# A change to a kernel

A Trainium2 kernel in raw Bass. Each change is traced through the code before it is run; then its result is given, and at the end why.

## The inputs

From the reference program:

~~~python
kernel_name = 'mk_early_fusion_d1_tok_img2048_r4_1f2298'
~~~

The reference program's inputs, by name, type and shape:

~~~text
x: float32 [8, 256, 64, 2]
txt: float32 [8, 128, 512]
L0_tok_log_dt: float32 [256]
L0_tok_log_w_real: float32 [256, 64]
L0_tok_w_imag: float32 [256, 64]
L0_attn_W_to_kv: float32 [128, 512]
L0_attn_W_compress: float32 [64, 128]
L0_attn_ln_gamma: float32 [64]
L0_attn_ln_beta: float32 [64]
L0_attn_W_q_comp: float32 [64, 64]
L0_attn_W_kv_comp: float32 [128, 64]
L0_attn_W_comp2lat: float32 [128, 64]
L0_attn_W_out_res: float32 [512, 128]
L0_attn_b_out_res: float32 [512]
L0_ffn_gate_weight: float32 [8, 512]
L0_ffn_gate_w: float32 [8, 352, 512]
L0_ffn_up_w: float32 [8, 352, 512]
L0_ffn_down_w: float32 [8, 512, 352]
L0_ffn_sh_gate_w: float32 [704, 512]
L0_ffn_sh_up_w: float32 [704, 512]
L0_ffn_sh_down_w: float32 [512, 704]
~~~

## The kernel

This version passes the check below. Parts that the changes do not touch are left out, as marked.

~~~python
from contextlib import ExitStack
import concourse.bass as bass
import numpy as np
from concourse import mybir
F32 = mybir.dt.float32
I32 = mybir.dt.int32
U32 = mybir.dt.uint32
F16 = mybir.dt.float16
ALU = mybir.AluOpType
ACT = mybir.ActivationFunctionType
AX = mybir.AxisListType
P = 128
B, H, N, D = 8, 256, 64, 512
TXT = 128
S = H + TXT
TB = S // P
NT = B * TB
ROWS = B * S
DC = 64
E, EG = 8, 4
F = 352
KC = D // P
FCH = [(0, P), (P, P), (2 * P, F - 2 * P)]
BLK = 2 * KC * F + len(FCH) * D
NSH = 2
NB = NSH + E
SLOT_TILES = (2 * ROWS + E * (P - 1)) // P
HALF = N
PW, AW = 64, 8
HC = 32
NCHUNK = H // HC
LN_EPS = 1e-5
SCALE = DC**-0.5
# ... lines 34 to 36 left out
WORK = 8784
TABLE_TURNS = 8
X_SCALE = 2.0**11
W_SCALE = 2.0**8
# ... lines 41 to 43 left out
PIECES = 8
PIECE = BLK // PIECES
MCH = 11
GCH, UCH = 6, 5
SHARED_PIECES = MCH + GCH
SP_COLS = 512
# ... lines 50 to 55 stand in the diff
        assert len(set(self.names)) == len(self.names)
    def at(self, name, i=0):
        n = self.names.index(name) + 1
        if not self.looped:
            return n
        return (i + 1) * len(self.names) + n
    def last(self, i=0):
# ... lines 63 to 65 left out
    def now(self, name):
        assert self.names[self.done % len(self.names)] == name, (name, self.names[self.done % len(self.names)])
# ... lines 68 to 70 left out
    cols, at = {}, 0
# ... lines 72 to 77 left out
LATE, NLATE = columns([
# ... lines 79 to 99 left out
def rope_table():
    dim = np.arange(0, DC, 2, dtype=np.float32) / np.float32(DC)
    inv = np.float32(1.0) / np.power(np.float32(10000.0), dim, dtype=np.float32)
# ... lines 103 to 117 left out
def build(nc, a):
    with ExitStack() as ctx:
        def sb(name, shape, dt=F32):
            return ctx.enter_context(nc.sbuf_tensor(name, shape, dt))
        def sem(name):
            return ctx.enter_context(nc.semaphore(name))
        def steps(name, names, looped=False):
            return Steps(sem(name), names, looped)
        big = sb("big", [P, NB * BLK])
        work = sb("work", [P, WORK])
        early = sb("early", [P, NEARLY])
        late = sb("late", [P, NLATE])
        gate_T = sb("gate_T", [P, KC * E])
        PS = ctx.enter_context(nc.psum_tensor("PS", [P, 8, 512], F32))
        def cut(tile, at, *dims):
            n = int(np.prod(dims))
            v = tile[:, at:at + n]
            if len(dims) == 1:
                return v
            names = "abcd"[:len(dims)]
            return v.rearrange(f"p ({' '.join(names)}) -> p {' '.join(names)}", **dict(zip(names, dims)))
# ... lines 139 to 146 left out
        Q = H * AW
# ... lines 148 to 156 left out
        MAG_B, CR, CI = cut(big, 0, Q), cut(big, 3 * Q, Q), cut(big, R2 + 9 * Q, Q)
        MAG_ZW = PS.rearrange("p b x -> p (b x)")
# ... lines 159 to 178 left out
        def htile(i, w):
            return htok[:, slot_of(i, w), :]
# ... lines 181 to 203 left out
        BASE, RHOB = cut(work, 12 * H, 3 * H), cut(work, 16 * H, 3 * H)
# ... lines 205 to 230 left out
        def tok_scalar(act):
# ... lines 232 to 236 left out
            for j in range(AW):
                last = act.activation(by_8(MAG_ZW)[:, :, j], RHOB[:, 0:2 * H], ACT.Exp, scale=float(j))
# ... lines 239 to 243 left out
            act.wait_ge(set_v.sem, set_v.at("fw"))
            for g in GROUPS:
                for j in range(AW):
                    out = by_8(TURN[:, g * Q:(g + 1) * Q])[:, :, j]
                    if g == 2:
                        last = act.activation(out, R, ACT.Identity, scale=float(j), bias=ec("phase"))
                    else:
                        last = act.activation(out, (RZ, RW)[g], ACT.Copy, scale=float(j))
                last.then_inc(set_a.now(f"t{g}"), 1)
            for g in GROUPS:
                part = slice(g * Q, (g + 1) * Q)
# ... lines 255 to 259 left out
            for j in range(AW):
                last = act.activation(by_8(MAG_B)[:, :, j], RHO, ACT.Exp, scale=float(j))
# ... lines 262 to 342 left out
        def tok_vector(dve):
            v = nc.vector
            def own():
                dve.wait_ge(set_v.sem, set_v.last())
# ... lines 347 to 411 left out
            v.tensor_tensor(X2, TH, X2, ALU.subtract).then_inc(set_v.now("t2"), 1)
            own()
            v.tensor_tensor(X2, X2, X1, ALU.subtract).then_inc(set_v.now("er"), 1)
            v.scalar_tensor_tensor(X3, SH, 2.0, CH, ALU.mult, ALU.mult).then_inc(set_v.now("t3"), 1)
# ... lines 416 to 418 left out
            v.tensor_tensor(X1, X3, WI, ALU.mult).then_inc(set_v.now("p1"), 1)
# ... lines 420 to 438 left out
            for g in GROUPS:
                part = slice(g * Q, (g + 1) * Q)
# ... lines 441 to 457 left out
            for g in range(2):
                part = slice(g * Q, (g + 1) * Q)
# ... lines 460 to 513 left out
        SHARED0 = SHARED_BLOCK * BLK
# ... lines 515 to 522 left out
        CN = alloc(PAIRS, 3, 2 * DC)
# ... lines 524 to 536 left out
        def small(*dims):
            at = st_at[0]
            st_at[0] += int(np.prod(dims))
            return cut(work, at, *dims)
        ST, MV, RS, VT, CVAR, CRS = small(NT, 6), small(NT, 2), small(NT), small(NT), small(NT), small(NT)
        NMAX, NMS, SUM, RSUM = small(2, 3), small(2, 3), small(2, 3), small(2, 3)
# ... lines 543 to 548 left out
        M01, TMAX = small(2, NT), small(NT)
        M0, M1 = M01[:, 0, :], M01[:, 1, :]
        TOT, INCL = small(E, NT), small(E, NT)
        NTILE, TINCL, BASE = small(E), small(E), small(E)
        SL, SLT, TOKV = small(2, NT), small(2, NT), small(2, NT)
        ident16 = small(P // 2).bitcast(F16)
        EXPT, EOFF = small(SLOT_TILES), small(SLOT_TILES).bitcast(I32)
        SLOTS = small(SLOT_TILES, 2)
        G_NUM = [small(2).bitcast(U32) for _ in range(2)]
        S_NUM = [small(2).bitcast(U32) for _ in range(2)]
        GATE16 = small(KC * E).bitcast(F16)
        AMX, ARC = small(2), small(2)
# ... lines 561 to 575 stand in the diff
        XT_SH = [x_turned(work, ro_at), x_turned(big, XT1_AT)]
        look_at = R2 + D + -(R2 + D) % 8
        XT_LOOK = [x_turned(big, look_at + u * 3 * D) for u in range(2)]
        assert (SHARED_BLOCK + 3) * BLK <= look_at and look_at + 6 * D <= (SHARED_BLOCK + 4) * BLK
        A_HIGH, A_LOW = (cut(work, ro_at + 3 * D + k * GCH * S // 2, GCH * S // 2).bitcast(F16).rearrange("p (m x) -> p m x", m=GCH) for k in range(2))
        SG_SH = [cut(work, ro_at + 3 * D + GCH * S, S), cut(work, x_at + PIECE, S)]
        assert ro_at + 3 * D + GCH * S + S <= st_at[0] and PIECE + S <= 2 * D
# ... lines 583 to 590 stand in the diff
        M_AT = 0
        ROW_IS = [cut(big, M_AT + u * NCOL * P, NCOL, P) for u in range(2)]
# ... lines 593 to 602 stand in the diff
        cm_a = steps("cm_a", ["cn0", "cn1", "wo", "cn2", "cn3"])
        SPREAD = ["d", "d2", "ve", "vo", "eps"]
        LN_PAIRS = ((0, 1), (1, 2), (2, PAIRS))
        ln_v = steps("ln_v", [x for g, (p0, p1) in enumerate(LN_PAIRS) for x in (
            [f"st{p}_{w}" for p in range(p0, p1) for w in W6] + [f"{x}_{g}" for x in SPREAD + ["sq", "cv"]]
            + [f"vc{p}" for p in range(p0, p1)] + [f"chn_{g}"])])
# ... lines 609 to 612 left out
        at_a = steps("at_a", [f"{x}{i}" for i in range(PAIRS) for x in (
            ["chT", "vs"] + [f"exp{bt}{t}_" for bt in range(2) for t in (1, 2, 0)] + ["pt0_", "pt1_", "oT"])])
# ... lines 615 to 623 left out
        lg_x, lg_high, lg_low, lg_logit, lg_read = (sem(f"lg_{n}") for n in ("x", "high", "low", "logit", "read"))
        ff_p, ff_silu, ff_mul, ff_hi, ff_lo, ff_add = (sem(f"ff_{n}") for n in ("p", "silu", "mul", "hi", "lo", "add"))
# ... lines 626 to 649 left out
        def out_weights(pe):
            pe.wait_ge(set_g.sem, set_g.at("wsum"))
            pe.wait_ge(tr_a.sem, tr_a.at(f"bank{2 * B - 1}"))
            pe.matmul(PS[:, 7, :], pc("lat_2"), pc("out_res_T"), start=True, stop=True).then_inc(cm_p.now("wo"), 1)
        def copy_turned(act, k):
            act.wait_ge(tr_p.sem, tr_p.at(f"bank{k}"))
            act.activation(tr_out(k), tr_in(k), ACT.Copy).then_inc(tr_a.now(f"bank{k}"), 1)
        def copy_compressed(act, p):
            act.wait_ge(cm_p.sem, cm_p.at(f"c{p}"))
            for half in range(2):
                bank = PS[:, C_BANK[p] + half, 0:3 * DC]
                act.activation(CN[:, p, half, :], bank[:, 0:2 * DC], ACT.Copy)
                last = act.activation(CN[:, p, 2, half * DC:(half + 1) * DC], bank[:, 2 * DC:3 * DC], ACT.Copy)
            last.then_inc(cm_a.now(f"cn{p}"), 1)
# ... lines 664 to 671 left out
        def own_ln():
            nc.vector.wait_ge(ln_v.sem, ln_v.last())
        def first_stats(p, w):
            nc.vector.bn_stats(ST[:, p * 6 + w, :], htile(p, w)).then_inc(ln_v.now(f"st{p}_{w}"), 1)
        def spread(g, t0, t1):
# ... lines 677 to 680 left out
            v.tensor_tensor(r, ST[:, at, 1], ST[:, at, 4], ALU.subtract).then_inc(did("d"), 1)
# ... lines 682 to 691 left out
        def squares(dve, g, p0, p1):
            v, at = nc.vector, slice(p0 * 6, p1 * 6)
            cn, sq = cn_groups(p0, p1), CSQ[:, 0:6 * (p1 - p0), :]
            dve.wait_ge(cm_a.sem, cm_a.at(f"cn{p1 - 1}"))
            v.tensor_tensor(sq, cn, cn, ALU.mult).then_inc(ln_v.now(f"sq_{g}"), 1)
            own_ln()
            v.tensor_reduce(CVAR[:, at], sq, AX.X, ALU.add).then_inc(ln_v.now(f"cv_{g}"), 1)
# ... lines 699 to 703 left out
        def scale_c(dve, g, p0, p1):
# ... lines 705 to 707 left out
            nc.vector.tensor_tensor(cn, cn, CRS[:, at].unsqueeze(2).broadcast_to([P, (p1 - p0) * 6, DC]), ALU.mult).then_inc(
# ... lines 709 to 721 left out
        def c_scale(pool, g, p0, p1):
            at = slice(p0 * 6, p1 * 6)
            pool.wait_ge(ln_v.sem, ln_v.at(f"vc{p1 - 1}"))
            pool.tensor_tensor(CRS[:, at], CVAR[:, at], lc("minus_half")[:, at], ALU.pow).then_inc(ln_g.now(f"crs_{g}"), 1)
        def bias(pool, p):
            for w in W6:
                pool.wait_ge(ln_v.sem, ln_v.at(f"st{p}_{w}"))
                pool.tensor_tensor(htile(p, w), htile(p, w), pc("bias"), ALU.add).then_inc(ln_g.now(f"hb{p}_{w}"), 1)
        def gpsimd_prologue(pool):
            pool.wait_ge(tr_p.sem, tr_p.at("bank0"))
            pool.wait_ge(s_late, 16)
            pool.tensor_copy(ident16, ident).then_inc(s_id16, 1)
            pool.wait_ge(s_gate, 16)
            high, low = GATE16[:, 0:KC * E], GATE16[:, KC * E:2 * KC * E]
            pool.tensor_tensor(gate_T[:], gate_T[:], lc("w_scale").broadcast_to([P, KC * E]), ALU.mult).then_inc(s_gate16, 1)
            pool.wait_ge(s_gate16, 1)
            pool.tensor_copy(high, gate_T[:]).then_inc(s_gate16, 1)
            pool.wait_ge(s_gate16, 2)
            pool.tensor_tensor(low, gate_T[:], high, ALU.subtract).then_inc(s_gate16, 1)
            pool.memset(WO, 0.0).then_inc(s_zero, 1)
            pool.wait_ge(s_zero, 1)
            pool.dma_start(x2_d[ROWS:ROWS + P, :], WO.bitcast(F16)).then_inc(s_padz, 16)
            pool.dma_start(out_d[ROWS:ROWS + P, :], WO).then_inc(s_padz, 16)
            c_scale(pool, 0, 0, 1)
            bias(pool, 0)
            pool.wait_ge(s_padz, 32)
            pool.sem_inc(s_pad, 1)
        LATE_BLOCKS = (1, 4, 6, 5, 7, 0, 8)
        SPLITS = SHARED_PIECES + PIECES * len(LATE_BLOCKS)
        FIRST_OF = {block: SHARED_PIECES + PIECES * k for k, block in enumerate(LATE_BLOCKS)}
        def piece_of(q):
            return LATE_BLOCKS[(q - SHARED_PIECES) // PIECES], (q - SHARED_PIECES) % PIECES
        def expert_of(block):
            return block if block < SHARED_BLOCK else block - NSH
        def piece_in(q):
            if q < SHARED_PIECES:
                return a["shared"][:, q * SP_COLS:(q + 1) * SP_COLS]
            block, k = piece_of(q)
            return a["weights"][expert_of(block)][:, k * PIECE:(k + 1) * PIECE]
        def piece_out(q, part):
            if q < SHARED_PIECES:
                at = 2 * SHARED0 + (part * SHARED_PIECES + q) * SP_COLS
                return WEIGHTS16[:, at:at + SP_COLS]
            block, k = piece_of(q)
            at = (2 * block + part) * BLK + k * PIECE
            return WEIGHTS16[:, at:at + PIECE]
# ... lines 768 to 774 stand in the diff
            if q in ON_POOL:
                eng.wait_ge(sp_low_g, ON_POOL.index(q) + 1)
            else:
                eng.wait_ge(sp_low_v, q + 1 - sum(k < q for k in ON_POOL))
        def lows_done(eng):
            eng.wait_ge(sp_low_v, SPLITS - len(ON_POOL))
            eng.wait_ge(sp_low_g, len(ON_POOL))
        PLACES = [place(q) for q in range(SPLITS)]
        def ahead(q):
            return next(k for k in (1, 2, 3) if k == 3 or PLACES[q] in PLACES[q - k - 1:q])
        def stage(q):
            if q < SHARED_PIECES:
                return STAGE_SHARED[PLACES[q]][:, 0:SP_COLS]
            return STAGE_LATE[PLACES[q]]
        def load_piece(act, q):
            if q < 2:
                act.wait_ge(nm_square, MCH - q)
            earlier = [k for k in range(q) if PLACES[k] == PLACES[q]]
            if earlier:
                low_done(act, earlier[-1])
            if SHARED_PIECES <= q < SHARED_PIECES + 4:
# ... lines 796 to 801 stand in the diff
            if q == 0:
                act.wait_ge(tok_v.sem, tok_v.at("P1_2"))
            if q == FIRST_OF[4]:
                act.wait_ge(at_p.sem, at_p.at(f"out5_{PAIRS - 1}"))
                act.wait_ge(os_v.sem, os_v.at(f"st5_{PAIRS - 1}"))
                act.wait_ge(ln_g.sem, ln_g.at(f"hb{PAIRS - 1}_5"))
            if q == FIRST_OF[6]:
                for b in range(2):
                    act.wait_ge(s_out[b], 3 * 16)
            if q == FIRST_OF[5]:
                act.wait_ge(lg_logit, 7)
            if q == FIRST_OF[7]:
                for b in range(2, 4):
                    act.wait_ge(s_out[b], 3 * 16)
            if q == FIRST_OF[0]:
                for u in range(3):
                    act.wait_ge(s_x2[u], B * 16)
                act.wait_ge(ro_v.sem, ro_v.at("slot_tok"))
            if q == FIRST_OF[8]:
                for b in range(4, 7):
                    act.wait_ge(s_out[b], 3 * 16)
            act.activation(piece_out(q, 0), stage(q), ACT.Copy, scale=W_SCALE).then_inc(sp_high, 1)
            if q in ON_POOL:
                act.wait_ge(sp_high, q + 1)
                act.activation(stage(q), stage(q), ACT.Copy, scale=W_SCALE).then_inc(sp_scaled, 1)
        def split_low(dve, q):
# ... lines 828 to 832 left out
            nc.vector.scalar_tensor_tensor(piece_out(q, 1), stage(q), W_SCALE, piece_out(q, 0), ALU.mult, ALU.subtract).then_inc(sp_low_v, 1)
        def split_low_g(pool, q):
            pool.wait_ge(sp_scaled, ON_POOL.index(q) + 1)
            pool.tensor_tensor(piece_out(q, 1), stage(q), piece_out(q, 0), ALU.subtract).then_inc(sp_low_g, 1)
        def norms(pe):
            pe.wait_ge(nm_square, MCH)
            pe.wait_ge(wb_a.sem, wb_a.at("wb"))
            pe.matmul(PS[:, 7, 0:MCH], lc("ones"), NORM, start=True, stop=True).then_inc(nb_p, 1)
        def bound(dve):
            v = nc.vector
            def own():
                dve.wait_ge(nb_v.sem, nb_v.last())
# ... lines 845 to 847 left out
            v.tensor_reduce(m(0), gate, AX.X, ALU.max).then_inc(nb_v.now("gmax"), 1)
            up = PS[:, 7, 1:MCH]
            v.tensor_reduce(m(2), up, AX.X, ALU.max).then_inc(nb_v.now("umax"), 1)
# ... lines 851 to 854 left out
        def bound_scales(dve):
            v, m = nc.vector, lambda k: NB_MAX[:, k:k + 1]
            dve.wait_ge(nb_g.sem, nb_g.at("root"))
            v.tensor_scalar(KSC, m(5), TOP / D / (X_SCALE * W_SCALE), None, ALU.mult).then_inc(nb_v.now("ksc"), 1)
            v.scalar_tensor_tensor(OSC, m(4), D / TOP / W_SCALE, m(5), ALU.mult, ALU.mult).then_inc(nb_v.now("osc"), 1)
# ... lines 860 to 862 left out
        def moments(dve, i, h):
# ... lines 864 to 870 left out
            dve.wait_ge(xm_v.sem, xm_v.last())
# ... lines 872 to 876 left out
        def norm_row(dve, t):
# ... lines 878 to 882 left out
            nc.vector.tensor_scalar(RX[t % 3], htile(i, w), MV[:, t, 0:1], RS[:, t:t + 1], ALU.subtract, ALU.mult).then_inc(lg_x, 1)
        def row_high(act, t):
# ... lines 885 to 887 left out
            act.activation(XS[t % 3][:, 0:D], RX[t % 3], ACT.Copy).then_inc(lg_high, 1)
# ... lines 889 to 893 left out
        def passes(pe, out, a_high, a_low, b_high, b_low, start, stop):
            pe.matmul(out, a_high, b_high, start=start, stop=False)
            pe.matmul(out, a_high, b_low, start=False, stop=False)
            return pe.matmul(out, a_low, b_high, start=False, stop=stop)
# ... lines 898 to 915 left out
        def ffn_tensor(pe, n0, n1):
            for n in range(n0, n1):
# ... lines 918 to 924 left out
                if u < MCH:
                    for c in range(KC):
                        at = 2 * SHARED0 + (u * KC + c) * P
                        high, low = (WEIGHTS16[:, at + part * NSH * BLK:at + part * NSH * BLK + P] for part in range(2))
# ... lines 929 to 945 left out
        def ffn_scalar(act, n0, n1):
            for n in range(n0, n1):
                b, u = divmod(n, SH_UNITS)
                if u in GATE_UNITS:
# ... lines 950 to 958 left out
                    act.activation(SG_SH[g % 2][rows_of(m), :], PS[0:P // 2 if m == HALF_M else P, bank_of(n), 0:S], ACT.Silu,
                                   scale=1 / (X_SCALE * W_SCALE)).then_inc(ff_silu, 1)
# ... lines 961 to 1060 left out
                pe.wait_ge(cm_a.sem, cm_a.at("wo"))
# ... lines 1062 to 1094 left out
            pe.wait_ge(cm_a.sem, cm_a.at("wo"))
# ... lines 1096 to 1201 left out
        def attn_vector(dve):
# ... lines 1203 to 1356 left out
            for u in range(3):
                dve.wait_ge(s_x2[u], B * 16)
# ... lines 1359 to 1372 left out
        def attn_gpsimd(pool):
# ... lines 1374 to 1377 left out
            for i in range(PAIRS - 1):
                for half in range(2):
                    deviation(pool, i, "ab"[half])
                    rows_low(pool, 6 * i + 3 * half)
                    if i == 0 and half == 1:
                        for q in range(MCH, SHARED_PIECES):
                            split_low_g(pool, q)
                        bias(pool, 2)
# ... lines 1386 to 1392 stand in the diff
            split_low_g(pool, next(late))
            rows_low(pool, 18)
            split_low_g(pool, next(late))
# ... lines 1396 to 1407 stand in the diff
        def v_scalar(act, i):
            act.wait_ge(at_p.sem, at_p.at(f"v{i}"))
            act.activation(VS, PS[:, 3, 0:S].rearrange("p (a b) -> p a b", a=3), ACT.Copy).then_inc(at_a.now(f"vs{i}"), 1)
        def exp_scalar(act, i):
            for bt in range(2):
                act.wait_ge(at_v.sem, at_v.at(f"nms{bt}_{i}"))
                for tb in (1, 2, 0):
                    act.activation(PR[bt][:, P_AT[tb]:P_AT[tb] + (tb + 1) * P], score(bt, tb), ACT.Exp,
                                   scale=SCALE, bias=NMS[:, bt, tb:tb + 1], accum_out=SUM[:, bt, tb:tb + 1]).then_inc(
                        at_a.now(f"exp{bt}{tb}_{i}"), 1)
        def probs_scalar(act, i, bt):
            act.wait_ge(at_p.sem, at_p.at(f"pt{bt}_{i}"))
            act.activation(PT[bt][:, 0:4 * P], PS[:, bt, :], ACT.Copy).then_inc(at_a.now(f"pt{bt}_{i}"), 1)
        def out_scalar(act, i):
            act.wait_ge(at_p.sem, at_p.at(f"O1_{i}"))
            act.activation(OT, PS[:, 3, 0:S], ACT.Copy).then_inc(at_a.now(f"oT{i}"), 1)
# ... lines 1424 to 1436 left out
        def attn_scalar(act):
# ... lines 1438 to 1455 left out
            act.wait_ge(cm_p.sem, cm_p.at("wo"))
            act.wait_ge(s_padz, 32)
            act.activation(WO, PS[:, 7, :], ACT.Copy).then_inc(cm_a.now("wo"), 1)
# ... lines 1459 to 1516 left out
            act.wait_ge(ro_v.sem, ro_v.at("lsub"))
            act.activation(SC, SC, ACT.Exp, scale=1 / (X_SCALE * W_SCALE)).then_inc(ro_a.now("exp"), 1)
# ... lines 1519 to 1521 left out
        def attn_sync(sp):
# ... lines 1523 to 1531 left out
            def store(b):
                for t in range(3):
                    sp.wait_ge(ff_add, 3 * b + t + 1)
                    sp.dma_start(out_d[(3 * b + t) * P:(3 * b + t + 1) * P, :], htile(b // 2, b % 2 * 3 + t)).then_inc(s_out[b], 16)
            def load_turned(b):
                if b >= 2:
                    sp.wait_ge(ff_p, (b - 2) * SH_UNITS + MCH)
# ... lines 1539 to 1566 left out
            sp.wait_ge(ff_p, B * SH_UNITS)
            sp.dma_start(big[:, SHARED0:SHARED0 + BLK], a["weights"][E - 1]).then_inc(s_nine, 16)
            store(7)
        ro_v = steps("ro_v", [
            "lmax", "lsub", "sum", "rsum", "score", "gs"]
# ... lines 1572 to 1578 stand in the diff
        ro_a = steps("ro_a", ["exp"])
        ro_p = steps("ro_p", ["count"] + [f"table{q}" for q in range(TABLE_TURNS)])
        def own():
            nc.vector.wait_ge(ro_v.sem, ro_v.last())
        def did(name):
            return ro_v.now(name)
# ... lines 1585 to 1587 left out
        def route_logits():
            nc.vector.wait_ge(lg_read, B)
            nc.vector.tensor_reduce(TMAX, LOG, AX.X, ALU.max).then_inc(did("lmax"), 1)
            own()
            nc.vector.tensor_tensor(SC, LOG, over(TMAX, E), ALU.subtract).then_inc(did("lsub"), 1)
        def pick(key, values, n, rank, best, sel, tmp):
            own()
            nc.vector.tensor_reduce(best, values, AX.X, ALU.max).then_inc(did("max_" + key), 1)
# ... lines 1596 to 1600 left out
            nc.vector.tensor_reduce(TMAX, tmp, AX.X, ALU.max).then_inc(did("mrk_" + key), 1)
# ... lines 1602 to 1605 left out
        def route_scores():
            nc.vector.wait_ge(ro_a.sem, ro_a.at("exp"))
            own()
            nc.vector.tensor_reduce(M0, SC, AX.X, ALU.add).then_inc(did("sum"), 1)
# ... lines 1610 to 1612 left out
            nc.vector.tensor_tensor(SC, SC, over(M1, E), ALU.mult).then_inc(did("score"), 1)
            own()
            nc.vector.tensor_reduce(GS, SC.rearrange("p t (g e) -> p (t g) e", g=EG), AX.X, ALU.max).then_inc(did("gs"), 1)
# ... lines 1616 to 1630 left out
        def route_counts():
            nc.vector.wait_ge(ro_p.sem, ro_p.at("count"))
            own()
            nc.vector.tensor_copy(TOT, PS[:, 7, NT * E:2 * NT * E].rearrange("p (t e) -> p e t", e=E)).then_inc(did("tot"), 1)
            nc.vector.tensor_copy(MS.rearrange("p t e -> p (t e)"), PS[:, 7, 0:NT * E]).then_inc(did("before"), 1)
# ... lines 1636 to 1643 left out
            nc.vector.tensor_scalar(NTILE, NTILE, MAGIC, None, ALU.subtract).then_inc(did("nt3"), 1)
# ... lines 1645 to 1647 left out
            nc.vector.tensor_tensor(BASE, TINCL, NTILE, ALU.subtract).then_inc(did("base"), 1)
            own()
            nc.vector.tensor_scalar(BASE, BASE, float(P), None, ALU.mult).then_inc(did("base2"), 1)
        def route_slots():
            own()
            nc.vector.tensor_tensor(INCL, INCL, TOT, ALU.subtract).then_inc(did("excl"), 1)
            own()
            nc.vector.tensor_tensor(INCL, INCL, BASE.unsqueeze(2).broadcast_to([P, E, NT]), ALU.add).then_inc(did("exclb"), 1)
# ... lines 1656 to 1658 left out
            for k, sel in enumerate((SEL0, SEL1)):
# ... lines 1660 to 1662 left out
                nc.vector.tensor_reduce(SL[:, k, :], TMP, AX.X, ALU.add).then_inc(did(f"r{k}"), 1)
        def route_table():
# ... lines 1665 to 1667 left out
            nc.vector.tensor_scalar(SLT, SLT, MAGIC, None, ALU.add).then_inc(did("t2"), 1)
            own()
            nc.vector.tensor_scalar(SLT, SLT, MAGIC, None, ALU.subtract).then_inc(did("t3"), 1)
            own()
            nc.vector.scalar_tensor_tensor(SL, SLT, -float(P), SL, ALU.mult, ALU.add).then_inc(did("row"), 1)
            for k in range(2):
                own()
                nc.vector.tensor_tensor(TOKV[:, k, :], lc("token"), SL[:, k, :], ALU.subtract).then_inc(did(f"tok{k}"), 1)
            own()
            nc.vector.tensor_tensor(EXPC[0:1], lc("slot_tile")[0:1].unsqueeze(2).broadcast_to([1, SLOT_TILES, E]),
                            TINCL[0:1].unsqueeze(1).broadcast_to([1, SLOT_TILES, E]), ALU.is_ge).then_inc(did("cmp"), 1)
            own()
            nc.vector.tensor_reduce(EXPT[0:1], EXPC[0:1], AX.X, ALU.add).then_inc(did("exp"), 1)
# ... lines 1681 to 1690 stand in the diff
            return x.rearrange("p k t -> p (k t)")
        def route_masks(q):
            u, cols = q % 2, slice(q * NCOL, (q + 1) * NCOL)
            over_cols = lambda x, n: flat(x)[:, cols].unsqueeze(2).broadcast_to([P, NCOL, n])
            across = lambda x, n: lc(x).unsqueeze(1).broadcast_to([P, NCOL, n])
            if q >= 2:
                nc.vector.wait_ge(ro_p.sem, ro_p.at(f"table{q - 2}"))
            nc.vector.tensor_tensor(ROW_IS[u], across("row", P), over_cols(SL, P), ALU.is_equal).then_inc(did(f"row_is{q}"), 1)
            nc.vector.tensor_tensor(TILE_IS[u][:, :, 1, :], across("slot_tile", SLOT_TILES), over_cols(SLT, SLOT_TILES), ALU.is_equal).then_inc(
                did(f"tile_is{q}"), 1)
            own()
            nc.vector.tensor_tensor(TILE_IS[u][:, :, 0, :], TILE_IS[u][:, :, 1, :], over_cols(TOKV, SLOT_TILES), ALU.mult).then_inc(
                did(f"tile_tok{q}"), 1)
            own()
            nc.vector.tensor_tensor(TILE_IS[u][:, :, 1, :], TILE_IS[u][:, :, 1, :], over_cols(M01, SLOT_TILES), ALU.mult).then_inc(
                did(f"tile_w{q}"), 1)
        def route_add(q):
# ... lines 1708 to 1714 left out
            if q == TABLE_TURNS - 1:
                own()
                nc.vector.tensor_scalar(SLOTS[:, :, 0].bitcast(U32), SLOTS[:, :, 0], lc("pad"), None, ALU.add).then_inc(did("slot_tok"), 1)
        def count(pe):
            pe.wait_ge(ro_v.sem, ro_v.at("sel"))
            sel = SEL.rearrange("p t e -> p (t e)")
            pe.matmul(PS[:, 7, 0:NT * E], lc("before"), sel, start=True, stop=True)
            pe.matmul(PS[:, 7, NT * E:2 * NT * E], lc("ones"), sel, start=True, stop=True).then_inc(ro_p.now("count"), 1)
        def slot_table(q):
            return PS[:, 7, 0:2 * SLOT_TILES].rearrange("p (c t) -> p c t", c=2)
        def make_table(pe, q):
            pe.wait_ge(ro_v.sem, ro_v.at(f"tile_w{q}"))
            if q:
                pe.wait_ge(ro_v.sem, ro_v.at(f"add{q - 1}"))
# ... lines 1729 to 1732 left out
        class Moe:
            def __init__(self, name, tiles, nb, per, head):
                self.tiles, self.nb, self.units = tiles, nb, tiles * nb
                self.per, self.head = per, head
                self.tt = per // nb
                self.turns = (self.units - head) // per
                assert head + self.turns * per + 1 == self.units and self.tt % 2 == 0
                (self.gate, self.up, self.xturn, self.down, self.aturn, self.silu, self.xcopy, self.acopy, self.mul,
                 self.top, self.top2, self.inv, self.high, self.low, self.y) = (sem(f"{name}_{k}") for k in (
                     "gate", "up", "xturn", "down", "aturn", "silu", "xcopy", "acopy", "mul",
                     "top", "top2", "inv", "high", "low", "y"))
            def run(self, eng, slot, between=None):
                for c in range(self.head):
                    slot(0, c)
                    if between is not None:
                        between(c)
                with eng.Fori(0, self.turns) as i:
                    for c in range(self.head, self.head + self.per):
                        slot(i, c)
                slot(self.turns, self.head)
            def unit(self, i, c):
                return i * self.per + c
            def tile(self, i, t):
                return i * self.tt + t
            def from_(self, i, c, n):
# ... lines 1758 to 1764 stand in the diff
        XB, GB, UB, TBK, OB = 0, (1, 2), (3, 4), 5, (6, 7)
        big16 = big[:].bitcast(F16)
        def moe_tensor(pe, m, offset, x_sem, between=None):
            nb = m.nb
            def passes(out, x_high, x_low, w_high, w_low, start, stop):
                pe.matmul(out, x_high, w_high, start=start, stop=False)
                pe.matmul(out, x_high, w_low, start=False, stop=False)
                return pe.matmul(out, x_low, w_high, start=False, stop=stop)
            def turn_x(i, t):
# ... lines 1774 to 1776 left out
                for c in range(2 * KC):
                    mm = pe.transpose(PS[:, XB, :].bitcast(F16)[:, c * P:(c + 1) * P], X16[t % 2][:, c * P:(c + 1) * P], ident16)
                mm.then_inc(m.xturn, 1)
            def product(i, c, k, wo):
                bank, done = ((GB[c % 2], m.gate), (UB[c % 2], m.up))[k]
                x = XT16[(c // nb) % 2]
                for ch in range(KC):
                    at = (k * KC + ch) * F
                    mm = passes(PS[:, bank, 0:F], x[:, ch * P:(ch + 1) * P], x[:, (KC + ch) * P:(KC + ch + 1) * P],
                                wo(at, F, P), wo(BLK + at, F, P), ch == 0, ch == KC - 1)
                mm.then_inc(done, 1)
            def turn_a(i, c):
                u = c % 2
# ... lines 1790 to 1797 stand in the diff
                wo = offset(pe, i, c)
                pe.wait_ge(m.acopy, m.unit(i, c + 1))
                if m.from_(i, c, 2):
                    pe.wait_ge(m.y, m.unit(i, c - 1))
                for j, (_, fw) in enumerate(FCH):
                    at = 2 * KC * F + j * D
                    high, low = (AT[u][0:fw, (part * len(FCH) + j) * P:(part * len(FCH) + j + 1) * P] for part in range(2))
                    mm = passes(PS[:, OB[u], :], high, low, wo(at, D, fw), wo(BLK + at, D, fw), j == 0, j == len(FCH) - 1)
                mm.then_inc(m.down, 1)
            def slot(i, c):
                wo = offset(pe, i, c)
                if c % nb == 0:
                    pe.wait_ge(m.xcopy, m.tile(i, c // nb + 1))
                if m.from_(i, c, 2):
                    pe.wait_ge(m.silu, m.unit(i, c - 1))
                    pe.wait_ge(m.mul, m.unit(i, c - 1))
                product(i, c, 0, wo)
                if m.from_(i, c, 1):
                    turn_a(i, c - 1)
                product(i, c, 1, wo)
# ... lines 1818 to 1825 left out
        def moe_scalar(act, m, split=None):
            nb = m.nb
            def copy_x(i, t):
# ... lines 1829 to 1831 left out
                act.activation(XT16[t % 2], PS[:, XB, :].bitcast(F16), ACT.Copy).then_inc(m.xcopy, 1)
            def copy_a(i, c):
                act.wait_ge(m.aturn, m.unit(i, c + 1))
                if m.from_(i, c, 2):
                    act.wait_ge(m.down, m.unit(i, c - 1))
                act.activation(AT[c % 2], PS[:, TBK, :].bitcast(F16)[:, 0:2 * len(FCH) * P], ACT.Copy).then_inc(m.acopy, 1)
            def slot(i, c):
                u = c % 2
                act.wait_ge(m.gate, m.unit(i, c + 1))
                if m.from_(i, c, 2):
                    act.wait_ge(m.low, m.unit(i, c - 1))
                act.activation(SG[u], PS[:, GB[u], 0:F], ACT.Silu, scale=1 / (X_SCALE * W_SCALE)).then_inc(m.silu, 1)
# ... lines 1844 to 1847 left out
                act.wait_ge(m.inv, m.unit(i, c + 1))
                if m.from_(i, c, 2):
                    act.wait_ge(m.aturn, m.unit(i, c - 1))
                act.activation(AC[u][:, 0:F], SG[u], ACT.Copy, scale=ARC[:, u:u + 1]).then_inc(m.high, 1)
# ... lines 1852 to 1856 left out
        def moe_vector(dve, m, result, split=None, between=None):
            v = nc.vector
            def slot(i, c):
                u = c % 2
                a, top, inv = SG[u], AMX[:, u:u + 1], ARC[:, u:u + 1]
                if m.from_(i, c, 2):
                    dve.wait_ge(m.down, m.unit(i, c - 1))
# ... lines 1864 to 1866 left out
                v.scalar_tensor_tensor(a, a, 1 / (X_SCALE * W_SCALE * W_SCALE), PS[:, UB[u], 0:F], ALU.mult, ALU.mult).then_inc(m.mul, 1)
# ... lines 1868 to 1870 left out
                v.tensor_reduce(top, a, AX.X, ALU.max, apply_absolute_value=True).then_inc(m.top, 1)
                dve.wait_ge(m.top, m.unit(i, c + 1))
                v.tensor_scalar(top, top, 1 / TOP, TINY, ALU.mult, ALU.max).then_inc(m.top2, 1)
                dve.wait_ge(m.top2, m.unit(i, c + 1))
                if m.from_(i, c, 2):
                    dve.wait_ge(m.high, m.unit(i, c - 1))
# ... lines 1877 to 1883 stand in the diff
            m.run(dve, slot, between)
            for c in (m.head - 1, m.head):
# ... lines 1886 to 1892 stand in the diff
        def routed_result(dve, i, t):
            u = t % 2
            if routed.from_(i, t, 2):
                dve.wait_ge(s_added, routed.tile(i, t))
# ... lines 1897 to 1906 stand in the diff
            def gather(i, t):
                u = t % 2
                if t >= 2:
                    pool.wait_ge(routed.xturn, i * 2 + (t - 1))
                pool.tensor_copy(G_NUM[u], numbers(i, t)).then_inc(s_gi, 1)
                pool.wait_ge(s_gi, i * 2 + (t + 1))
                pool.sem_inc(s_go, 1)
                pool.indirect_dma_start(X16[u], None, x2_d, bass.IndirectOffsetOnAxis(ap=G_NUM[u][:, 0:1], axis=0)).then_inc(
                    s_x[u], 16)
            def scatter(i, t):
# ... lines 1917 to 1919 left out
                pool.sem_inc(s_added, 1)
                pool.tensor_copy(S_NUM[u], numbers(i, t)).then_inc(s_si, 1)
                pool.wait_ge(s_si, i * 2 + (t + 1))
                pool.wait_ge(routed.y, i * 2 + (t + 1))
                pool.sem_inc(s_go, 1)
# ... lines 1925 to 1932 stand in the diff
                gather(0, t + ahead)
                scatter(0, t)
            turns = (SLOT_TILES - ahead - 2) // 2
            with pool.Fori(0, turns) as i:
                for t in range(2, 4):
                    gather(i, t + ahead)
                    scatter(i, t)
            for t in range(2 * turns + 2, SLOT_TILES):
                if t + ahead < SLOT_TILES:
                    gather(0, t + ahead)
# ... lines 1943 to 1960 stand in the diff
        def _(sp):
            tok_sync(sp)
            attn_sync(sp)
        @block.scalar
        def _(act):
            tok_scalar(act)
            attn_scalar(act)
            moe_scalar(act, routed, nine_scalar)
        @block.gpsimd
# ... lines 1970 to 1973 left out
        @block.vector
        def _(dve):
            tok_vector(dve)
            attn_vector(dve)
            moe_vector(dve, routed, routed_result, nine_vector)
        @block.tensor
        def _(pe):
            tok_tensor(pe)
# ... lines 1982 to 1988 stand in the diff
                elif c == routed.head - 1:
                    pe.wait_ge(nine_low, PIECES)
            moe_tensor(pe, routed, routed_offset, s_x, between)
def declare(nc, a):
    a["x2"] = nc.dram_tensor("x2_dram", (ROWS + P, 2 * D), F16, kind="Internal").ap()
    a["out"] = nc.dram_tensor("out_dram", (ROWS + P, D), F32, kind="ExternalOutput").ap()
def layouts(x):
# ... lines 1996 to 1998 left out
        t = np.zeros((2 * DC, 2 * DC), w.dtype)
        t[:DC, :DC] = w
        t[DC:, DC:] = w
        return t
    def chunks(w):
        return w.T.reshape(KC, P, -1).transpose(1, 0, 2)
    def block(gate, up, down):
        d = np.zeros((len(FCH) * P, D), down.dtype)
        d[:F] = down.T
        return np.concatenate([chunks(gate).reshape(P, -1), chunks(up).reshape(P, -1),
                               d.reshape(len(FCH), P, D).transpose(1, 0, 2).reshape(P, -1)], 1)
    def shared_block():
        gate, up, down = (x[f"L0_ffn_sh_{k}_w"] for k in ("gate", "up", "down"))
        half = np.concatenate([gate[UCH * P:], up[UCH * P:]], 0)
        order = []
        for m in range(UCH):
            if m == HALF_M:
                order.append(half)
            order += [gate[m * P:(m + 1) * P], up[m * P:(m + 1) * P]]
        both_T = np.concatenate(order, 0).T.reshape(KC, P, MCH, P).transpose(1, 2, 0, 3).reshape(P, -1)
        last = np.concatenate([np.zeros((P // 2, D), down.dtype), down.T[UCH * P:]], 0)
        d = np.insert(down.T[:UCH * P].reshape(UCH, P, D), HALF_M, last, 0).transpose(1, 0, 2).reshape(P, -1)
# ... lines 2021 to 2054 left out
~~~

## The check

Each version is built for the chip and then run in the instruction-level simulator with its race detector on. The run must end, and the outputs must be finite and agree with the reference within bounds. A version can fail by a data race, a semaphore race, a deadlock, NaN or inf, wrong values, a read of memory that it has not written, or a refusal by the build. The simulator fills memory that was never written with NaN and refuses most reads of bytes that still belong to an earlier tile.

## Change 1, to the kernel above

~~~diff
--- before.py
+++ after.py
@@ -50,6 +50,8 @@
 SH_UNITS = MCH + 3
 GATE_UNITS, UP_UNITS, HALF_M = (0, 2, 4, 5, 7, 9), (1, 3, 4, 6, 8, 10), 2
 SHARED_BLOCK = 2
+LAST_BLOCK = SHARED_BLOCK + 1
+NINE_FROM = 3
 class Steps:
     def __init__(self, sem, names, looped=False):
         self.sem, self.names, self.looped, self.done = sem, list(names), looped, 0
@@ -561,15 +563,16 @@
         st_at[0] += -st_at[0] % 8
         STAGE0 = small(PIECE)
         x_at = st_at[0]
-        X = [small(D) for _ in range(2)]
+        small(2 * D)
         ro_at = st_at[0]
-        AC = [small(3 * P).bitcast(F16) for _ in range(2)]
+        AC = [small(F).bitcast(F16) for _ in range(2)]
         XT = [small(D) for _ in range(2)]
         SG = [small(F) for _ in range(2)]
         AT = [small(3 * P).bitcast(F16) for _ in range(2)]
         YO = [small(D) for _ in range(2)]
         assert st_at[0] <= WORK
         EXPC = cut(work, sc_at, SLOT_TILES, E)
+        X = [htile(0, 2), htile(0, 5)]
         X16, XT16 = [x.bitcast(F16) for x in X], [x.bitcast(F16) for x in XT]
         def x_turned(tile, at):
             return tile[:, at:at + 3 * D].bitcast(F16).rearrange("p (t k x) -> p t k x", t=3, k=2 * KC)
@@ -583,8 +586,8 @@
         TXT_T1 = cut(work, ro_at, 3, AW, P)
         STAGE = [STAGE0, cut(work, x_at, PIECE)]
         STAGE_SHARED = STAGE + [cut(work, ro_at + 3 * AW * P + k * PIECE, PIECE) for k in range(2)]
-        STAGE_LATE = STAGE + [cut(big, 6 * D + k * PIECE, PIECE) for k in range(2)]
-        assert 3 * AW * P + 2 * PIECE <= 3 * D + GCH * S + S and 6 * D + 2 * PIECE <= BLK
+        STAGE_LATE = STAGE + [cut(big, 6 * D + k * PIECE, PIECE) for k in range(2)] + [cut(work, ro_at + k * PIECE, PIECE) for k in range(2)]
+        assert 3 * AW * P + 2 * PIECE <= 3 * D + GCH * S + S and 6 * D + 2 * PIECE <= BLK and 2 * PIECE <= 3 * D
         def stage_of(k):
             return STAGE[k][:, 0:SP_COLS]
         NCOL = 2 * NT // TABLE_TURNS
@@ -593,10 +596,10 @@
         TILE_IS = [cut(big, M_AT + 2 * NCOL * P + u * 2 * NCOL * SLOT_TILES, NCOL, 2, SLOT_TILES) for u in range(2)]
         assert 2 * NCOL * (P + 2 * SLOT_TILES) <= 6 * D
         x2_d, out_d = a["x2"], a["out"]
-        s_zero, s_padz, s_pad, s_ac, s_gate16, s_id16 = (sem(n) for n in ("s_zero", "s_padz", "s_pad", "s_ac", "s_gate16", "s_id16"))
+        s_zero, s_padz, s_pad, s_gate16, s_id16 = (sem(n) for n in ("s_zero", "s_padz", "s_pad", "s_gate16", "s_id16"))
         s_x2 = [sem(f"s_x2_{u}") for u in range(3)]
         s_xt, s_xt_look = [sem(f"s_xt{u}") for u in range(2)], [sem(f"s_xt_look{u}") for u in range(2)]
-        s_stage = [sem(f"s_stage{u}") for u in range(4)]
+        s_stage = [sem(f"s_stage{u}") for u in range(6)]
         nm_load, nm_square = [sem(f"nm_load{u}") for u in range(2)], sem("nm_square")
         s_out = [sem(f"s_out{b}") for b in range(B)]
         cm_p = steps("cm_p", ["c0", "c1", "wo", "c2", "c3"])
@@ -768,7 +771,8 @@
         def place(q):
             if q < SHARED_PIECES:
                 return q % 4 if q < MCH else q % 2
-            return q % 2 if piece_of(q)[0] in (0, 8) else q % 4
+            k = q - FIRST_OF[0]
+            return q % 4 if k < 0 else k % 2 if k < 4 else (4, 5, 0, 1)[k % 4]
         ON_POOL = tuple(range(MCH, SHARED_PIECES)) + tuple(
             q for q in range(SHARED_PIECES, SPLITS) if (q - SHARED_PIECES) % 2 or 16 <= q - SHARED_PIECES < 40)
         def low_done(eng, q):
@@ -796,6 +800,8 @@
                 act.wait_ge(cm_p.sem, cm_p.at(f"c{PAIRS - 1}"))
             if q == 2:
                 act.wait_ge(tok_p.sem, tok_p.at(f"mm{NCHUNK - 1}b"))
+            if PLACES[q] >= 4:
+                act.wait_ge(ff_p, 6 * SH_UNITS + MCH)
             act.dma_start(stage(q), piece_in(q)).then_inc(s_stage[PLACES[q]], 16)
         def split(act, q):
             act.wait_ge(s_stage[PLACES[q]], 16 * (PLACES[:q + 1].count(PLACES[q])))
@@ -1386,7 +1392,7 @@
                     if i == 1 and half == 1:
                         bias(pool, 3)
                         c_scale(pool, 2, 2, PAIRS)
-            late = iter(ON_POOL[SHARED_PIECES - MCH:])
+            late = iter(ON_POOL[SHARED_PIECES - MCH:-6])
             deviation(pool, 3, "a")
             split_low_g(pool, next(late))
             deviation(pool, 3, "b")
@@ -1396,12 +1402,6 @@
             rows_low(pool, 21)
             for q in late:
                 split_low_g(pool, q)
-            clear_rest(pool)
-        def clear_rest(pool):
-            pool.wait_ge(ff_p, 6 * SH_UNITS + MCH)
-            for u in range(2):
-                for part in range(2):
-                    pool.memset(AC[u][:, part * len(FCH) * P + F:(part + 1) * len(FCH) * P], 0.0).then_inc(s_ac, 1)
         def q_scalar(act, i):
             act.wait_ge(at_p.sem, at_p.at(f"ct{i}"))
             act.activation(CH_T, PS[:, 3, 0:S], ACT.Identity, scale=pc("gamma"), bias=pc("beta")).then_inc(at_a.now(f"chT{i}"), 1)
@@ -1572,7 +1572,7 @@
             + [f"{x}{k}" for k in "gh" for x in ("max_", "eq_", "rk_", "mrk_", "sel_", "out_")] + ["gsel", "ms"]
             + [f"{x}{k}" for k in "01" for x in ("max_", "eq_", "rk_", "mrk_", "sel_", "out_")] + ["sel"]
             + ["tot", "before", "incl", "nt", "nt2", "nt3", "tincl", "base", "base2", "excl", "exclb", "slot"]
-            + ["p0", "r0", "p1", "r1", "t", "t2", "t3", "row", "tok0", "tok1", "cmp", "exp", "expc", "exp2", "block", "eoff"]
+            + ["p0", "r0", "p1", "r1", "t", "t2", "t3", "row", "tok0", "tok1", "cmp", "exp", "expc", "exp2", "exp7", "block", "block7", "eoff"]
             + [f"{x}0" for x in ("row_is", "tile_is", "tile_tok", "tile_w")]
             + [x for q in range(TABLE_TURNS) for x in [f"{y}{q + 1}" for y in ("row_is", "tile_is", "tile_tok", "tile_w")
                                                        if q + 1 < TABLE_TURNS] + [f"add{q}"]] + ["slot_tok"])
@@ -1681,10 +1681,13 @@
             own()
             nc.vector.tensor_scalar(EXPT[0:1], EXPT[0:1], float(E - 1), None, ALU.min).then_inc(did("expc"), 1)
             own()
-            past = EXPC[0:1, :, 0]
+            past, last = EXPC[0:1, :, 0], EXPC[0:1, :, 1]
             nc.vector.tensor_scalar(past, EXPT[0:1], float(SHARED_BLOCK), float(NSH), ALU.is_ge, ALU.mult).then_inc(did("exp2"), 1)
+            nc.vector.tensor_scalar(last, EXPT[0:1], float(E - 1), float(LAST_BLOCK - E + 1 - NSH), ALU.is_ge, ALU.mult).then_inc(did("exp7"), 1)
             own()
             nc.vector.tensor_tensor(EXPT[0:1], EXPT[0:1], past, ALU.add).then_inc(did("block"), 1)
+            own()
+            nc.vector.tensor_tensor(EXPT[0:1], EXPT[0:1], last, ALU.add).then_inc(did("block7"), 1)
             own()
             nc.vector.tensor_scalar(EOFF[0:1], EXPT[0:1], float(2 * BLK), None, ALU.mult).then_inc(did("eoff"), 1)
         def flat(x):
@@ -1758,7 +1761,7 @@
                 return not isinstance(i, int) or c >= n
             def ends(self, i, c):
                 return c % self.nb == self.nb - 1 and not (isinstance(i, int) and self.unit(i, c) == self.units - 1)
-        routed = Moe("ro", SLOT_TILES, 1, 4, 7 + (SLOT_TILES - 4) % 4)
+        routed = Moe("ro", SLOT_TILES, 1, 4, 11 + (SLOT_TILES - 4) % 4)
         s_x = [sem(f"s_x{u}") for u in range(2)]
         s_nine, nine_high, nine_low = sem("s_nine"), sem("nine_high"), sem("nine_low")
         s_gi, s_si, s_add, s_added, s_go = (sem(n) for n in ("s_gi", "s_si", "s_add", "s_added", "s_go"))
@@ -1790,8 +1793,10 @@
                 pe.wait_ge(m.low, m.unit(i, c + 1))
                 if m.from_(i, c, 1):
                     pe.wait_ge(m.acopy, m.unit(i, c))
-                for j in range(2 * len(FCH)):
-                    mm = pe.transpose(PS[:, TBK, :].bitcast(F16)[:, j * P:(j + 1) * P], AC[u][:, j * P:(j + 1) * P], ident16)
+                for part in range(2):
+                    for j, (at, fw) in enumerate(FCH):
+                        to = (part * len(FCH) + j) * P
+                        mm = pe.transpose(PS[0:fw, TBK, :].bitcast(F16)[:, to:to + P], AC[u][:, part * F + at:part * F + at + fw], ident16)
                 mm.then_inc(m.aturn, 1)
             def down(i, c):
                 u = c % 2
@@ -1877,7 +1882,7 @@
                 v.reciprocal(inv, top).then_inc(m.inv, 1)
                 dve.wait_ge(m.inv, m.unit(i, c + 1))
                 dve.wait_ge(m.high, m.unit(i, c + 1))
-                v.scalar_tensor_tensor(AC[u][:, len(FCH) * P:len(FCH) * P + F], a, inv, AC[u][:, 0:F], ALU.mult, ALU.subtract).then_inc(
+                v.scalar_tensor_tensor(AC[u][:, F:2 * F], a, inv, AC[u][:, 0:F], ALU.mult, ALU.subtract).then_inc(
                     m.low, 1)
                 if split is not None and isinstance(i, int):
                     split(dve, i, c)
@@ -1886,7 +1891,7 @@
                 dve.wait_ge(m.down, m.unit(m.turns, c + 1))
                 result(dve, m.turns, c)
         def routed_offset(pe, i, c):
-            wo = pe.value_load(at_tile(EOFF[0:1], i, c), min_val=0, max_val=(NB - 1) * 2 * BLK)
+            wo = pe.value_load(at_tile(EOFF[0:1], i, c), min_val=0, max_val=(NB - 2) * 2 * BLK)
             return lambda at, width, k: big16[0:k, bass.ds(wo + at, width)]
         def at_tile(x, i, t):
             return x[:, t + i * routed.tt:t + i * routed.tt + 1] if isinstance(i, int) else x[:, bass.ds(i * routed.tt + t, 1)]
@@ -1897,10 +1902,6 @@
             nc.vector.tensor_scalar(YO[u], PS[:, OB[u], :], AMX[:, u:u + 1], at_tile(SLOTS[:, :, 1], i, t), ALU.mult,
                                     ALU.mult).then_inc(routed.y, 1)
         def routed_gpsimd(pool):
-            pool.wait_ge(ro_v.sem, ro_v.at("slot_tok"))
-            pool.wait_ge(ff_lo, B * GCH)
-            lows_done(pool)
-            pool.wait_ge(s_pad, 1)
             def numbers(i, t):
                 x = SLOTS.rearrange("p t c -> p (t c)").bitcast(U32)
                 return x[:, 2 * t:2 * t + 2] if isinstance(i, int) else x[:, bass.ds(i * 4 + t * 2, 2)]
@@ -1925,8 +1926,17 @@
                 pool.indirect_dma_start(out_d, bass.IndirectOffsetOnAxis(ap=S_NUM[u][:, 0:1], axis=0), YO[u], None,
                                         compute_op=ALU.add).then_inc(s_add, 16)
             ahead = 3
-            for t in range(ahead):
-                gather(0, t)
+            late = iter(ON_POOL[-6:])
+            for q in late:
+                if q == ON_POOL[-4]:
+                    pool.wait_ge(ro_v.sem, ro_v.at("slot_tok"))
+                    pool.wait_ge(s_pad, 1)
+                    for b in range(2):
+                        pool.wait_ge(s_out[b], 3 * 16)
+                    gather(0, 0)
+                    gather(0, 1)
+                split_low_g(pool, q)
+            gather(0, 2)
             for b in range(B):
                 pool.wait_ge(s_out[b], 3 * 16)
             for t in range(2):
@@ -1943,18 +1953,18 @@
                 scatter(0, t)
             pool.wait_ge(s_add, SLOT_TILES * 16)
         def nine_scalar(act, i, c):
-            if c < PIECES:
-                if c == 0:
+            k = c - NINE_FROM
+            if 0 <= k < PIECES:
+                if k == 0:
                     act.wait_ge(s_nine, 16)
-                    for b in range(B):
-                        act.wait_ge(s_out[b], 3 * 16)
-                at = 2 * (NB - 1) * BLK + c * PIECE
-                act.activation(big16[:, at:at + PIECE], big[:, SHARED0 + c * PIECE:SHARED0 + (c + 1) * PIECE], ACT.Copy, scale=W_SCALE).then_inc(nine_high, 1)
+                at = 2 * LAST_BLOCK * BLK + k * PIECE
+                act.activation(big16[:, at:at + PIECE], big[:, SHARED0 + k * PIECE:SHARED0 + (k + 1) * PIECE], ACT.Copy, scale=W_SCALE).then_inc(nine_high, 1)
         def nine_vector(dve, i, c):
-            if c < PIECES:
-                at = 2 * (NB - 1) * BLK + c * PIECE
-                dve.wait_ge(nine_high, c + 1)
-                nc.vector.scalar_tensor_tensor(big16[:, at + BLK:at + BLK + PIECE], big[:, SHARED0 + c * PIECE:SHARED0 + (c + 1) * PIECE], W_SCALE,
+            k = c - NINE_FROM
+            if 0 <= k < PIECES:
+                at = 2 * LAST_BLOCK * BLK + k * PIECE
+                dve.wait_ge(nine_high, k + 1)
+                nc.vector.scalar_tensor_tensor(big16[:, at + BLK:at + BLK + PIECE], big[:, SHARED0 + k * PIECE:SHARED0 + (k + 1) * PIECE], W_SCALE,
                                                big16[:, at:at + PIECE], ALU.mult, ALU.subtract).then_inc(nine_low, 1)
         block = ctx.enter_context(nc.Block())
         @block.sync
@@ -1982,7 +1992,6 @@
             attn_tensor(pe)
             pe.wait_ge(ro_v.sem, ro_v.at("slot_tok"))
             lows_done(pe)
-            pe.wait_ge(s_ac, 4)
             def between(c):
                 if c == 0:
                     pe.wait_ge(ff_add, NT)
~~~

### Trace

1. The diff, in order.
 - Constants: LAST_BLOCK = 3, NINE_FROM = 3.
 - X leaves the work scratch for `[htile(0, 2), htile(0, 5)]`; its 2*D words stay reserved. AC shrinks from 384 to 352 words each.
 - STAGE_LATE gains places 4 and 5 at `ro_at + k * PIECE`; s_stage grows to six; s_ac goes.
 - `place(q)` changes from block 0 on, and places 4 and 5 wait on ff_p.
 - The last six pool splits move into routed_gpsimd; clear_rest goes.
 - ro_v gains exp7 and block7, which map expert 7 to block 3.
 - The Moe head becomes 11 + 3 = 14.
 - turn_a makes six transposes of widths 128, 128, 96 per part into `PS[0:fw, TBK]`.
 - The low half moves to AC[F:2F]; max_val becomes (NB-2)*2*BLK.
 - routed_gpsimd drops its waits on ff_lo and lows_done; gathers 0 and 1 come earlier.
 - nine_* runs in slots 3 to 10 into block 3; PE drops its s_ac wait.

2. Space. After ro_at: AC 704 + XT 1024 + SG 704 + AT 768 + YO 1024 = 4224 words. The kept assert needs 3*512 + 6*384 + 384 = 4224 ≤ 4224, which holds exactly. STAGE_SHARED ends at 3072 + 1088 = 4160. The total shrinks by 64 words, so WORK still holds.

3. Expert mapping. For EXPT = 7: past = 2 and last = 3 - 8 + 1 - 2 = -6, so the block is 7 + 2 - 6 = 3. Expert 6 gives 8, the maximum that max_val allows. The names run exp2, exp7, block, block7, eoff in the same order as the calls, and `own()` stands before each dependent read. exp2 and exp7 write different columns of EXPC, whose reduce is already complete.

4. Does block 3 still hold live data when nine_scalar writes it? The shared low halves sit there (`part * NSH * BLK`) and PE reads them until the last ff_p. Sync waits `ff_p, B * SH_UNITS` before the load that posts s_nine, and k == 0 waits s_nine. The chain is closed. The raw copy in block 2 is likewise behind ff_p.

5. Could expert 7 be needed before slot 14? SLOT_TILES = 7160 // 128 = 55; head 14, turns 10, 14 + 40 + 1 = 55. Each token picks two different experts, so expert 7 has at most 3072 of the 6144 rows, and experts 0 to 6 fill at least 24 tiles first. PE waits nine_low ≥ 8 at c = 13. nine_low gets its eight increments in slots 3 to 10, so there is no cycle.

6. Stages. FIRST_OF[0] = 17 + 40 = 57, SPLITS = 73. Places: 57..60 → 0,1,0,1; 61 → 4, 62 → 5, 63 → 0, 64 → 1; 65 → 4, and so on to 72 → 1. Do block 0's low halves overwrite stages 2 and 3 (words 3072..4160) while pieces 54 and 55 are still read? Load 57 has place 0, whose last user is 56, so ACT waits for pool's low of 56. Pool counts its lows in order, so 54 and 55 are done before any block 0 write.

7. Places 4 and 5 lie over XT_SH[0], words ro_at..ro_at+1088 of 1536. The wait is ff_p ≥ 6*14 + 11 = 95, the point at which batch 6, the last even one, has finished its products. Later writers there are AC and XT[0], reached only after PE's `lows_done(pe)` allows the first turn_x. That covers both the DVE and the pool lows.

8. Removed waits on pool. ff_lo and lows_done guarded X in the old scratch. Now pool does lows 62 and 64, then waits slot_tok, s_pad, s_out[0] and s_out[1], gathers 0 and 1, and goes on with 66 to 72. Is x2 complete in DRAM by then? split_low_g(62) waits sp_scaled from ACT, which at q = 57 waited `s_x2[u], B * 16`; the chain holds. gather(0, 2) waits xturn ≥ 1, which needs all lows, and pool has issued them by then. No cycle.

9. Do the tiles of X collide with expert blocks? Tiles (0,2) and (0,5) belong to batches 0 and 1, and their stores are awaited. `slot_of` is left out, so whether they lie in the now unused block 9 is not shown. The old nine_scalar waited for every store before writing block 9, so htok does reach into it. Nothing printed shows a collision.

10. turn_a. The transpose of AC[:, part*352+256 : part*352+352] gives a [96, 128] output at `PS[0:96, 5]`. Quadrants 0 to 2 are written, and the operands are legal. The f16 columns 256..383 and 640..767 of bank 5 on partitions 96..127 are now written by no transpose. Previously two of the six 128-wide transposes wrote them, from pads that clear_rest had zeroed.

11. Who reads those bytes? `act.activation(AT[c % 2], PS[:, TBK, :].bitcast(F16)[:, 0:2 * len(FCH) * P], ACT.Copy)` is unchanged: all 128 partitions, all 768 columns. So partitions 96..127 take whatever bank 5 held earlier. They are not unwritten: the exponentials into MAG_ZW, 2*256*8 = 4096 words, cover all eight banks. The Trainium skill's PSUM page says the `first_mm` clear touches bits and not data, so the old contents stay.

12. What are those contents? The units before the routed part write fp32 sums (`PS[..., bank_of(n), 0:S]`, S = 384 words); bank_of is left out, but no printed line clears bank 5 afterwards. Read as f16, each fp32 word's low half is arbitrary mantissa bits, and about 1 pattern in 32 has an all-ones exponent, which is inf or NaN. The columns are 128 words on 32 partitions, 4096 low halves, so around 128 non-finite values enter the ACT Copy and AT.

13. Do they reach the output? down reads `AT[u][0:fw, ...]` with fw = 96 for the last chunk, so rows 96..127 are not multiplied. The results stay right; the non-finite values exist only on the way. The old kernel spent four memsets and a semaphore to zero pads whose transposes also landed only in these unused rows, which suggests that finiteness on the way matters.

14. Weighing. Ordering, space, mapping and deadlock close. Two uncertain places remain: slot_of for X, and the copy of stale fp32 halves through f16. The second is met at the first copy_a on every schedule and would be reported as NaN or inf on the way, if intermediate values are checked. The forecast is that failure, with a pass a close alternative should only outputs be checked.

Verdict before the run: it produces NaN or inf (chance of passing: 46 in 100).

### Result

The version produced NaN or inf.

~~~text
NonfiniteError: PS has 130 nan elements, 0.13224283854166669%
~~~

## Trying a fix

Steps 10 to 12 found this fault. The percentage gives 130 / 0.0013224283854 = 98304 elements, which is 128 * 768: exactly the PS operand of `copy_a`. The 130 nan elements match the stale f16 halves on partitions 96..127 that the narrower transposes leave unwritten.

~~~diff
--- before.py
+++ after.py
@@ -1840,5 +1840,8 @@
                 if m.from_(i, c, 2):
                     act.wait_ge(m.down, m.unit(i, c - 1))
-                act.activation(AT[c % 2], PS[:, TBK, :].bitcast(F16)[:, 0:2 * len(FCH) * P], ACT.Copy).then_inc(m.acopy, 1)
+                at, fw = FCH[-1]
+                out, turned = (x[:, 0:2 * len(FCH) * P].rearrange("p (a b) -> p a b", a=2) for x in (AT[c % 2], PS[:, TBK, :].bitcast(F16)))
+                act.activation(out[:, :, 0:at], turned[:, :, 0:at], ACT.Copy)
+                act.activation(out[0:fw, :, at:at + P], turned[0:fw, :, at:at + P], ACT.Copy).then_inc(m.acopy, 1)
             def slot(i, c):
                 u = c % 2
~~~

The first copy reads the full-width chunks on 128 partitions, the second reads the last chunk of both parts on 96, so together they read just what `turn_a` writes and `down` uses. ScalarE is in order and `m.acopy` still rises once per unit. The remaining risk is a hidden fault after the first `copy_a`, in the block 3 writes, the loop or the placement of X; the ordering checked in the trace makes that less likely. Chance of passing: 86 in 100.

The patched version passed the check.

The run confirms that the stale bytes were the fault and that nothing hidden behind the first `copy_a` fails in the simulator; the patched version was not run on a chip. The patch cures the fault: rows 96..127 of each last chunk are no longer read. It keeps the whole change and gives up one ScalarE instruction for `copy_a`, which is now two. No other printed place needs mending.

## Why change 1 failed

The rule is that a read of PSUM must meet no NaN, because the check refuses it at the read, whether or not a later instruction uses the value. That rule comes from the message. Old bytes that read as finite numbers would not trip it. Before the change, 128-wide transposes of pads that `clear_rest` had zeroed put finite values in these bytes. On a chip (not run) the failing version would likely be unharmed, because `down` reads `AT[u][0:fw, ...]`, never rows 96..127 of the last chunk. Both versions hand `down` the same values, so the patch matters to the check and not to the outputs.

The trace in hindsight. The forecast was right, and steps 10 to 12 decided it. Step 12 rested on the unprinted `bank_of` for the older contents, and step 13's view that finiteness "on the way matters" was an inference; the message settles that such values are checked when read. Step 9 rested on the unprinted `slot_of`. The patched version leaves X, the stage places, the expert mapping and the pool order as they were, and it passed, so those doubts close for the simulator only.

To carry over. When a change narrows a PSUM write, in partitions or in columns, check that each later read of that bank narrows too, or that the bytes left out are known to hold finite values and do not still belong to an earlier tile. Otherwise the read takes in older bits, which viewed as another dtype can be NaN even if nothing uses the copied values.
